# A change to a kernel

A Trainium2 kernel in raw Bass. Each change is traced through the code before it is run; then its result is given, and at the end why.

## The inputs

From the reference program:

~~~python
kernel_name = 'mk_flamingo_gated_d1_seqx_r2_b094e6'
~~~

The reference program's inputs, by name, type and shape:

~~~text
x: float32 [2, 1024, 2048]
ctx_4096: float32 [2, 2048, 2048]
g_xattn: float32 [1]
g_ffn: float32 [1]
L0_xattn_x1_scale: float32 [1]
L0_xattn_x1_zp: float32 [1]
L0_xattn_x2_scale: float32 [1]
L0_xattn_x2_zp: float32 [1]
L0_ffn_W_up: float32 [2048, 2048]
L0_ffn_gate_w: float32 [4, 2048]
L0_ffn_expert_bias: float32 [4]
L0_ffn_lora_A: float32 [4, 8, 2048]
L0_ffn_lora_B: float32 [4, 2048, 8]
~~~

## The kernel

This version passes the check below.

~~~python
import concourse.bass as bass
from concourse import mybir
from contextlib import ExitStack
F32, BF16, F16, I32, I16 = (mybir.dt.float32, mybir.dt.bfloat16, mybir.dt.float16, mybir.dt.int32,
                            mybir.dt.int16)
F32R = mybir.dt.float32r
ALU = mybir.AluOpType
ACT = mybir.ActivationFunctionType
AX = mybir.AxisListType
P = 128
MAGIC = float(2 ** 23)
EPS = 1e-5
HIGH = -4096
LINKS = 9
def build(nc, x, ctx, w, b_t, scal, out):
    ROWS, D = x.shape
    TILES = ROWS // P
    KT = D // P
    PER = TILES // 2
    NB = 512
    NCH = D // NB
    KG = 4
    CT = ctx.shape[0]
    CB = CT // 2
    E, R = 4, 8
    EXT = E + E * R
    ZR = 3 * E * R
    WC = D + EXT
    CUT = [0, 416, 832, 1248, 1666, WC]
    GROUP = 8
    XB = 5
    HEAD = 4
    LEAD = 3
    KEEP = 4
    BY_PE = 2
    HALF = KT // 2
    SPARE = 5
    YS = 2.0 ** 9
    WS = 2.0 ** 14
    UN = 1.0 / (YS * WS)
    x_t = x.rearrange("(t p) d -> t p d", p=P)
    w_t = w.rearrange("(n p) d -> n p d", p=P)
    o_t = out.rearrange("(t p) d -> t p d", p=P)
    wrow_d = nc.dram_tensor("w_back_row", (KT, P), F32).ap()
    h_t = nc.dram_tensor("h_scratch", (TILES - KEEP, P, D), F32).ap()
    order = [(t, n) for n in range(2) for t in range(LEAD)] + [(LEAD, 0), (LEAD, 1)] + [
        (t, n) for a in (0, 2) for n in range(2, NCH) for t in (a, a + 1)] + [
        (t, n) for t in range(HEAD, TILES) for n in range(NCH)]
    place = {tn: g for g, tn in enumerate(order)}
    ROT = (0, 1, 2, 3, 4, 7)
    es = ExitStack()
    with es:
        def sb(name, shape, dt):
            return es.enter_context(nc.sbuf_tensor(name, shape, dt))
        def sem(name):
            return es.enter_context(nc.semaphore(name))
        ARENA = 2 * KT * WC
        SHIFT = ARENA - CT * D
        arena = sb("arena", [P, ARENA], F16)
        X = sb("rows", [P, XB, D], F32)
        T = sb("normed", [P, WC], F32)
        HL = sb("halves", [P, 2, D], F16)
        YT = sb("rows_T", [P, 2, 2, KT, P], F16)
        S0 = sb("stage0", [P, WC], F32)
        with nc.sbuf_tensor("stage1", [P, WC], F32) as S1:
            pass
        Bst = sb("b_stack", [P, WC], F32R)[0:ZR, 0:D]
        Braw = S1[0:ZR, 0:D]
        WR = S0[:, 0:D]
        arena_bf = arena[:, :].bitcast(BF16)
        arena_i16 = arena[:, :].bitcast(I16)
        q1T = YT[:, :, :, :, :].rearrange("p a h k m -> p (a h k m)").bitcast(BF16).rearrange(
            "p (b k m) -> p b k m", b=4, k=KT)
        def q1(t):
            return HL[:, t % 2, :].bitcast(BF16)
        def q1_i16(t):
            return HL[:, t % 2, :].bitcast(I16)
        def Q(b, n, kt):
            a = SHIFT + ((b * NCH + n) * KT + kt) * NB
            return arena_bf[:, a:a + NB]
        def Qc(c, integer=False):
            a = SHIFT + c * D
            return (arena_i16 if integer else arena_bf)[:, a:a + D]
        def early(i):
            a = SHIFT + CB * D + i * 2 * D
            return arena[:, a:a + 2 * D].bitcast(F32)
        def W(kt, half, a=0, b=WC):
            return arena[:, (2 * kt + half) * WC + a:(2 * kt + half) * WC + b]
        stage = [S0[:, 0:D], S1[:, 0:D], early(6), early(7)]
        def ctx_stage(c):
            if c < CB:
                return c % 8, early(c % 8), c - 8
            i = (c - CB) % 4 if c < CB + 12 else (c - CB) % 2
            return 8 + i, stage[i], {2: 14, 3: 15}.get(i) if c < CB + 4 else (c - 4 if c < CB + 14 else c - 2)
        loads_c = [[k for k in range(CT) if ctx_stage(k)[0] == i] for i in range(12)]
        wbuf = [T, S0, S1]
        W_LOADS = [(n, n % 3) for n in range(HALF)] + [
            (8, 2), (9, 0), (10, 1), (11, 2), (12, 0), (13, 1), (14, 2), (15, 1)] + [
            (8, 2), (9, 1), (10, 0), (11, 2), (12, 1), (13, 0), (14, 2), (15, 1)]
        def w_loaded(i):
            return 16 * sum(1 for n, k in W_LOADS[:i + 1] if k == W_LOADS[i][1])
        NS = 10
        sc = sb("scal", [P, NS], F32)
        dv = sb("derived", [P, 25], F32)
        idb = sb("ident_bf", [P, P], BF16)
        idh = sb("ident_h", [P, P], F16)
        idf = sb("ident_f", [P, P], F32)
        d1 = sb("delta1_parts", [P, 3, P], BF16)
        bn = sb("bn", [P, 2, 4, 6], F32)
        ln = sb("ln", [P, 2, 12], F32)
        rsum = sb("rsum", [P, 2], F32)
        wsum = sb("wsum", [P, KT], F32)
        wp = sb("wpow", [P, KT], F32)
        wa = sb("wscale", [P, KT], F32)
        wc = sb("wback", [P, KT], F32)
        rt = sb("route", [P, 3, E], F32)
        prio = sb("prio", [P, E], F32)
        rm = sb("route_max", [P, 2], F32)
        z0 = sb("z", [P, E * R], F32)
        zb = sb("z_stack", [P, 3, E * R], F32)
        zT = sb("z_stack_T", [ZR, P], F32)
        names = ("rs1 rs2 nrs1 c1 c2 m1 m2 dl1 dl2 tx tf coef cd ce pm PM rPM sc2 gs dh ct").split()
        V = {n: dv[:, i:i + 1] for i, n in enumerate(names)}
        s1, z1, s2, z2, gx, gf = (sc[:, i:i + 1] for i in range(6))
        bias_row = sc[:, 6:6 + E]
        def L(u, name):
            i = "mean var ve sd u au bu rstd nmr qn qs qb".split().index(name)
            return ln[:, u % 2, i:i + 1]
        bank = [es.enter_context(nc.psum_tensor(f"bank{i}", [P, NB], F32)) for i in range(8)]
        TR = [bank[5][:, :], bank[6][:, :]]
        ZP = bank[7][0:ZR, 0:P]
        s_scal = sem("scal_loaded"); s_braw = sem("b_loaded"); s_bhi = sem("b_high")
        s_bst = sem("b_stack_ready")
        s_x = [sem(f"row_tile_loaded{i}") for i in range(XB + 1)]
        s_xg = [sem(f"row_tile_loaded_by_pool{i}") for i in range(XB)]
        s_hg = [sem(f"h_tile_stored{i}") for i in range(XB + 1)]
        s_x0 = [sem(f"first_tile_part_loaded{i}") for i in range(3)]
        s_st = [sem(f"out_tile_stored{i}") for i in range(XB)]
        s_c = [sem(f"ctx_loaded{i}") for i in range(12)]
        s_w = [sem(f"w_loaded{i}") for i in range(3)]
        s_id = sem("constants_made"); s_idb = sem("ident_bf_made"); s_d1 = sem("delta1_parts_made"); s_dv = sem("derived_step"); s_tanh = sem("tanh_done")
        s_pool = sem("pool_step")
        s_bn = sem("bn_done"); s_ag = sem("aggr_done"); s_ve = sem("var_eps"); s_sd = sem("sd_done")
        s_nt = sem("newton_step"); s_sb = sem("quant_scale_ready"); s_norm = sem("normed")
        s_qi = sem("q1_rounded"); s_q1 = sem("q1_ready"); s_xp = sem("x_corrected"); s_rs = sem("row_term")
        s_tr = sem("transposed"); s_ev = sem("transposes_out")
        s_evb = sem("second_half_out")
        s_mm = sem("chunk_done"); s_epi = sem("chunk_out")
        s_cr = sem("ctx_rounded"); s_q2 = sem("ctx_ready")
        s_sum = sem("w_abs_sum"); s_wp = sem("w_pow"); s_wa = sem("w_scale"); s_hi = sem("w_high")
        s_lo = sem("w_ready")
        s_pm = sem("pow_max"); s_PM = sem("pow_max_all")
        s_yh = sem("y_high"); s_yl = sem("y_low"); s_yt = sem("yT_group"); s_ye = sem("yT_out")
        s_wc = sem("w_back_scale"); s_wr0 = sem("w_back_row_parked"); s_wr = sem("w_back_row_loaded")
        s_dt = sem("y_transposed_by_dma")
        s_m2 = sem("chunk2_done"); s_dl = sem("delta_done"); s_rt = sem("route_step"); s_zs = sem("z_stack_ready")
        s_zt = sem("z_transposed"); s_ze = sem("zT_ready"); s_e2 = sem("chunk2_out")
        block = es.enter_context(nc.Block())
        def turn(u):
            if u >= TILES:
                u -= KEEP
            return u if u < SPARE else u - 1
        def slot(u):
            return XB if u == SPARE else turn(u) % XB
        loads = [u for u in range(2 * TILES) if not TILES <= u < TILES + KEEP]
        by_pool = [u for u in range(SPARE + 1, TILES)] + [TILES + KEEP]
        def count(u, among):
            return 16 * sum(1 for v in among if v <= u and slot(v) == slot(u))
        def Xc(u, a, b):
            return T[:, a:b] if u == SPARE else X[:, slot(u), a:b]
        def Xt(u):
            return Xc(u, 0, D)
        def loaded(u):
            if u in by_pool:
                return s_xg[slot(u)], count(u, by_pool)
            return s_x[slot(u)], count(u, [v for v in loads if v not in by_pool])
        def stored(u):
            if u < TILES:
                return s_hg[slot(u)], count(u, range(TILES - KEEP))
            return s_st[slot(u)], count(u, range(TILES, 2 * TILES))
        def former(u):
            return max(v for v in range(u) if slot(v) == slot(u) and not TILES - KEEP <= v < TILES)
        def rows_of(s):
            return TILES - KEEP + s if s < KEEP else s - KEEP
        @block.sync
        def _(sp):
            def row(u):
                if u >= TILES:
                    sp.wait_ge(*stored(former(u)))
                if u >= TILES:
                    sp.wait_ge(*stored(u - TILES - KEEP))
                    src = h_t[u - TILES - KEEP]
                else:
                    src = x_t[u]
                sp.dma_start(Xt(u), src).then_inc(s_x[slot(u)], 16)
            def ctx_tile(c):
                i, buf, frees = ctx_stage(c)
                if frees is not None and frees >= 0:
                    sp.wait_ge(s_cr, frees + 1)
                sp.dma_start(buf, ctx[c]).then_inc(s_c[i], 16)
            def load_w(i):
                n, k = W_LOADS[i]
                before = [j for j in range(i) if W_LOADS[j][1] == k]
                if not before:
                    if k:
                        sp.wait_ge(s_cr, CT)
                    else:
                        sp.wait_ge(*stored(SPARE))
                if before:
                    j = before[-1]
                    if HALF <= j < KT:
                        sp.wait_ge(s_sum, j + 1)
                    else:
                        sp.wait_ge(s_lo, j + 1 if j < HALF else j - HALF + 1)
                if i == KT + 2:
                    sp.wait_ge(s_yl, 1)
                sp.dma_start(wbuf[k][:, :], w_t[n]).then_inc(s_w[k], 16)
            sp.dma_start(sc[:, :], scal).then_inc(s_scal, 16)
            for i in range(3):
                sp.dma_start(Xc(0, i * 512, (i + 1) * 512), x_t[0, :, i * 512:(i + 1) * 512]).then_inc(s_x0[i], 16)
            sp.dma_start(Xc(0, 1536, D), x_t[0, :, 1536:D]).then_inc(s_x[0], 16)
            row(1)
            ctx_tile(0)
            ctx_tile(1)
            row(2)
            for c in range(2, 6):
                ctx_tile(c)
            row(3)
            ctx_tile(6)
            ctx_tile(7)
            for c in range(8, 14):
                ctx_tile(c)
            row(4)
            ctx_tile(14)
            ctx_tile(15)
            row(5)
            for c in range(16, CT):
                ctx_tile(c)
            for i in range(KT + 8):
                load_w(i)
            sp.wait_ge(s_lo, 15)
            sp.dma_start(Braw, b_t).then_inc(s_braw, 16)
            sp.wait_ge(s_wc, 1)
            sp.dma_start(wrow_d.rearrange("k p -> p k"), wc[:, :],
                         allow_slow_non_contiguous=True).then_inc(s_wr0, 16)
            sp.wait_ge(s_wr0, 16)
            sp.wait_ge(s_lo, KT)
            sp.dma_start(WR, wrow_d.rearrange("k p -> (k p)").unsqueeze(0).to_broadcast([P, D])).then_inc(s_wr, 16)
            for s in range(BY_PE, TILES):
                if s + 3 < TILES:
                    row(TILES + s + 3)
                sp.wait_ge(s_yl, s + 1)
                sp.wait_ge(s_m2, 5 * (s - 1))
                sp.dma_start_transpose(YT[:, s % 2].rearrange("p h k m -> p (h k) m"),
                                       HL[:, :, :].rearrange("p h d -> p (h d)")).then_inc(s_dt, 16)
        @block.gpsimd
        def _(pool):
            for m in (idb, idh, idf):
                nc.gpsimd.memset(m[:, :], 0.0).then_inc(s_pool, 1)
            pool.wait_ge(s_pool, 3)
            nc.gpsimd.affine_select(out=idb[:, :], in_=idb[:, :], compare_op=ALU.not_equal, fill=1.0, base=0,
                                    pattern=[[-1, P]], channel_multiplier=1).then_inc(s_idb, 1)
            for m in (idh, idf):
                nc.gpsimd.affine_select(out=m[:, :], in_=m[:, :], compare_op=ALU.not_equal, fill=1.0, base=0,
                                        pattern=[[-1, P]], channel_multiplier=1).then_inc(s_id, 1)
            for e in range(E):
                nc.gpsimd.memset(prio[:, e:e + 1], float(E - e)).then_inc(s_id, 1)
            nc.gpsimd.memset(d1[:, :, :], 0.0).then_inc(s_id, 1)
            def row(u):
                pool.wait_ge(*stored(former(u)))
                if u >= TILES:
                    pool.wait_ge(*stored(u - TILES - KEEP))
                    src = h_t[u - TILES - KEEP]
                else:
                    src = x_t[u]
                nc.gpsimd.dma_start(Xt(u), src).then_inc(s_xg[slot(u)], 16)
            def store(t):
                pool.wait_ge(s_epi, place[(t, NCH - 1)] + 1)
                nc.gpsimd.dma_start(h_t[t], Xt(t)).then_inc(s_hg[slot(t)], 16)
            store(0)
            store(1)
            row(6)
            row(7)
            store(2)
            store(3)
            row(8)
            row(9)
            store(4)
            store(5)
            row(10)
            store(6)
            for t in range(7, TILES - KEEP):
                store(t)
                row(t + 4)
            row(TILES + KEEP)
            pool.wait_ge(s_pm, 1)
            nc.gpsimd.partition_all_reduce(V["PM"], V["pm"], P, bass.bass_isa.ReduceOp.max).then_inc(s_PM, 1)
        @block.scalar
        def _(act):
            A = nc.scalar.activation
            def sqrt(u):
                act.wait_ge(s_ve, u + 1)
                A(L(u, "sd"), L(u, "ve"), ACT.Sqrt).then_inc(s_sd, 1)
            def quant(t):
                act.wait_ge(s_sb, t + 1)
                if t >= 2:
                    act.wait_ge(s_tr, 2 * (t - 1))
                A(q1_i16(t), Xt(t), ACT.Relu, bias=L(t, "qb"), scale=L(t, "qs")).then_inc(s_qi, 1)
                with act.If_ne(flag2, 0):
                    act.wait_ge(s_q1, t + 1)
                    if t >= 1:
                        act.wait_ge(s_tr, 2 * t)
                    A(q1(t + 1), q1(t), ACT.Identity, accum_out=rsum[:, 0:1]).then_inc(s_rs, 1)
                    act.wait_ge(s_rs, 2 * t + 1)
                    A(rsum[:, 1:2], rsum[:, 0:1], ACT.Identity, bias=V["ce"], scale=V["cd"]).then_inc(s_rs, 1)
                    act.wait_ge(s_rs, 2 * t + 2)
                    A(Xt(t), Xt(t), ACT.Identity, bias=rsum[:, 1:2]).then_inc(s_xp, 1)
                with act.Else():
                    act.sem_inc(s_xp, 1)
            def evac(t):
                for g in range(1 if t < HEAD else 2):
                    act.wait_ge(s_tr, 2 * t + g + 1)
                    if t >= 4:
                        act.wait_ge(s_mm, place[(t - 4, NCH - 1)] + 1)
                    A(q1T[:, t % 4, GROUP * g:GROUP * (g + 1), :].rearrange("p k m -> p (k m)"),
                      TR[g].bitcast(BF16), ACT.Copy).then_inc(s_ev, 1)
            def ctx_round(c):
                i, buf, frees = ctx_stage(c)
                act.wait_ge(s_c[i], 16 * (loads_c[i].index(c) + 1))
                if c >= CB:
                    act.wait_ge(s_cr, CB if c < CB + 12 else CB + 12)
                A(Qc(c, True), buf, ACT.Relu, bias=z2, scale=V["rs2"]).then_inc(s_cr, 1)
            def abs_sum(n):
                k = W_LOADS[n][1]
                act.wait_ge(s_w[k], w_loaded(n))
                dst = wbuf[k][:, :]
                if n < HALF:
                    act.wait_ge(s_mm, NCH * PER)
                    dst = arena[:, n * 2 * WC:(n + 1) * 2 * WC].bitcast(F32)
                A(dst, wbuf[k][:, :], ACT.Abs, accum_out=wsum[:, n:n + 1]).then_inc(s_sum, 1)
            def w_high(n):
                i = n if n < HALF else n + HALF
                k = W_LOADS[i][1]
                act.wait_ge(s_wa, n + 1 if n < HALF else KT)
                act.wait_ge(s_w[k], w_loaded(i))
                if n >= HALF:
                    act.wait_ge(s_mm, place[(TILES - 1, (n - HALF) // 2)] + 1)
                A(W(n, 0), wbuf[k][:, :], ACT.Identity, scale=wa[:, n:n + 1]).then_inc(s_hi, 1)
            def y_high(s):
                act.wait_ge(s_norm, s + 1)
                if s == 0:
                    act.wait_ge(s_tr, 2 * TILES)
                elif s <= BY_PE:
                    act.wait_ge(s_yt, 4 * s)
                    act.wait_ge(s_yl, s)
                else:
                    act.wait_ge(s_dt, 16 * (s - BY_PE))
                u = TILES + s
                if s < BY_PE:
                    A(HL[:, 0, :], Xt(u), ACT.Identity, bias=L(u, "nmr"), scale=L(u, "rstd")).then_inc(s_yh, 1)
                else:
                    A(HL[:, 0, :], T[:, 0:D], ACT.Identity, scale=L(u, "rstd")).then_inc(s_yh, 1)
            def z_out(s):
                act.wait_ge(s_zt, s + 1)
                if s >= 1:
                    act.wait_ge(s_dl, 5 * s)
                A(zT[:, :].bitcast(F32R), ZP, ACT.Copy).then_inc(s_ze, 1)
            def store2(s):
                u = TILES + s
                act.wait_ge(s_e2, 5 * (s + 1))
                act.dma_start(o_t[rows_of(s)], Xt(u)).then_inc(s_st[slot(u)], 16)
            def store_last(c0, c1):
                s = TILES - 1
                u = TILES + s
                a, b = max(CUT[c0] - EXT, 0), CUT[c1] - EXT
                act.wait_ge(s_e2, 5 * s + c1)
                act.dma_start(o_t[rows_of(s), :, a:b], Xc(u, a, b)).then_inc(s_st[slot(u)], 16)
            act.wait_ge(s_scal, 16)
            A(V["tx"], gx, ACT.Tanh).then_inc(s_tanh, 1)
            A(V["tf"], gf, ACT.Tanh).then_inc(s_tanh, 1)
            flag2 = act.alloc_register("delta2_bits")
            act.wait_ge(s_dv, 11)
            act.reg_load(flag2, V["dl2"][0:1, :].bitcast(I32))
            sqrt(0)
            quant(0)
            ctx_round(0)
            sqrt(1)
            evac(0)
            ctx_round(1)
            quant(1)
            ctx_round(2)
            sqrt(2)
            evac(1)
            quant(2)
            ctx_round(3)
            ctx_round(4)
            evac(2)
            ctx_round(5)
            sqrt(3)
            ctx_round(6)
            quant(3)
            ctx_round(7)
            ctx_round(8)
            evac(3)
            for c in range(9, 15):
                ctx_round(c)
            sqrt(4)
            ctx_round(15)
            quant(4)
            sqrt(5)
            ctx_round(16)
            quant(5)
            evac(4)
            for c in range(17, 20):
                ctx_round(c)
            def period(p, a, b, c):
                a()
                if p + 2 < TILES:
                    sqrt(p + 2)
                evac(p + 1)
                if p + 2 < TILES:
                    quant(p + 2)
                b()
                c()
            for p in range(4, 8):
                period(p, lambda: ctx_round(3 * p + 8), lambda: ctx_round(3 * p + 9), lambda: ctx_round(3 * p + 10))
            period(8, lambda: abs_sum(0), lambda: w_high(0), lambda: abs_sum(1))
            for p in range(9, 12):
                n = 2 * p - 17
                period(p, lambda: (w_high(n), abs_sum(n + 1)), lambda: w_high(n + 1), lambda: abs_sum(n + 2))
            period(12, lambda: (w_high(7), abs_sum(8)), lambda: abs_sum(9), lambda: abs_sum(10))
            period(13, lambda: abs_sum(11), lambda: abs_sum(12), lambda: abs_sum(13))
            period(14, lambda: abs_sum(14), lambda: (sqrt(TILES), abs_sum(15)), lambda: y_high(0))
            sqrt(TILES + 1)
            for n in range(8, 14):
                w_high(n)
            y_high(1)
            for n in range(14, KT):
                w_high(n)
            z_out(0)
            for s in range(1, TILES - 1):
                store2(s - 1)
                z_out(s)
                sqrt(TILES + s + 1)
                y_high(s + 1)
            store2(TILES - 2)
            z_out(TILES - 1)
            store_last(0, 4)
            store_last(4, 5)
            for i in range(XB):
                last = max(stored(u)[1] for u in range(TILES, 2 * TILES) if slot(u) == i)
                act.wait_ge(s_st[i], last + 16 if i == slot(2 * TILES - 1) else last)
        @block.vector
        def _(dve):
            v = nc.vector
            steps = [0]
            def step(ins):
                steps[0] += 1
                ins.then_inc(s_dv, 1)
                dve.wait_ge(s_dv, steps[0])
            dve.wait_ge(s_scal, 16)
            step(v.reciprocal(V["rs1"], s1))
            step(v.reciprocal(V["rs2"], s2))
            step(v.tensor_scalar(V["nrs1"], V["rs1"], -1.0, None, ALU.mult))
            for zz, c, m, dl in ((z1, "c1", "m1", "dl1"), (z2, "c2", "m2", "dl2")):
                step(v.tensor_scalar(V[c], zz, 0.0, 255.0, ALU.max, ALU.min))
                step(v.tensor_scalar(V[c], V[c], MAGIC, -MAGIC, ALU.add, ALU.add))
                step(v.tensor_scalar(V[m], V[c], -1.0, None, ALU.mult))
                step(v.tensor_tensor(V[dl], zz, V[c], ALU.subtract))
            def delta_parts():
                dve.wait_ge(s_id, 3 + E)
                step(v.tensor_scalar(V["ct"], V["dl1"], -1.0, None, ALU.mult))
                for i in range(3):
                    step(v.tensor_scalar(d1[:, i, :], d1[:, i, :], V["ct"], None, ALU.add))
                    if i < 2:
                        step(v.tensor_tensor(V["ct"], V["ct"], d1[:, i, 0:1], ALU.subtract))
                dve.sem_inc(s_d1, 1)
            def moments(u):
                if u < TILES + KEEP and u >= TILES:
                    source = (s_epi, place[(rows_of(u - TILES), NCH - 1)] + 1)
                else:
                    source = loaded(u)
                for i in range(4):
                    if u == 0 and i < 3:
                        dve.wait_ge(s_x0[i], 16)
                    elif i == 3 or u > 0:
                        dve.wait_ge(*source)
                    v.bn_stats(bn[:, u % 2, i, :], Xc(u, i * 512, (i + 1) * 512)).then_inc(s_bn, 1)
                dve.wait_ge(s_bn, 4 * (u + 1))
                v.bn_aggr(ln[:, u % 2, 0:2], bn[:, u % 2, :, :].rearrange("p a b -> p (a b)")).then_inc(s_ag, 1)
                dve.wait_ge(s_ag, u + 1)
                v.tensor_scalar(L(u, "ve"), L(u, "var"), EPS, None, ALU.add).then_inc(s_ve, 1)
            def newton(u, f):
                dve.wait_ge(s_sd, u + 1)
                v.reciprocal(L(u, "u"), L(u, "sd")).then_inc(s_nt, 1)
                dve.wait_ge(s_nt, 5 * u + 1)
                v.scalar_tensor_tensor(out=L(u, "au"), in0=L(u, "u"), scalar=L(u, "u"), in1=L(u, "ve"), op0=ALU.mult,
                                       op1=ALU.mult).then_inc(s_nt, 1)
                dve.wait_ge(s_nt, 5 * u + 2)
                v.tensor_scalar(L(u, "bu"), L(u, "au"), 0.5 * f, -1.5 * f, ALU.mult, ALU.add).then_inc(s_nt, 1)
                dve.wait_ge(s_nt, 5 * u + 3)
            def quant_scale(t):
                newton(t, 1.0)
                v.scalar_tensor_tensor(out=L(t, "qn"), in0=L(t, "u"), scalar=L(t, "bu"), in1=V["rs1"], op0=ALU.mult,
                                       op1=ALU.mult).then_inc(s_nt, 1)
                v.scalar_tensor_tensor(out=L(t, "qs"), in0=L(t, "u"), scalar=L(t, "bu"), in1=V["nrs1"], op0=ALU.mult,
                                       op1=ALU.mult).then_inc(s_nt, 1)
                dve.wait_ge(s_nt, 5 * t + 5)
                v.scalar_tensor_tensor(out=L(t, "qb"), in0=L(t, "mean"), scalar=L(t, "qn"), in1=z1, op0=ALU.mult,
                                       op1=ALU.add).then_inc(s_sb, 1)
            def norm(s):
                u = TILES + s
                newton(u, -YS)
                v.tensor_tensor(L(u, "rstd"), L(u, "u"), L(u, "bu"), ALU.mult).then_inc(s_nt, 1)
                dve.wait_ge(s_nt, 5 * u + 4)
                v.scalar_tensor_tensor(out=L(u, "nmr"), in0=L(u, "mean"), scalar=-1.0, in1=L(u, "rstd"), op0=ALU.mult,
                                       op1=ALU.mult).then_inc(s_nt, 1)
                dve.wait_ge(s_nt, 5 * u + 5)
                if s == 0:
                    dve.wait_ge(s_sum, 13)
                elif s == 1:
                    dve.wait_ge(s_lo, 14)
                else:
                    dve.wait_ge(s_yl, s)
                    dve.wait_ge(s_bst, 2)
                if s < BY_PE:
                    v.tensor_scalar(T[:, 0:D], Xt(u), L(u, "mean"), L(u, "rstd"), ALU.subtract,
                                    ALU.mult).then_inc(s_norm, 1)
                else:
                    dve.wait_ge(s_wr, 16)
                    v.scalar_tensor_tensor(out=T[:, 0:D], in0=Xt(u), scalar=L(u, "mean"), in1=WR, op0=ALU.subtract,
                                           op1=ALU.mult).then_inc(s_norm, 1)
            def clip(t):
                dve.wait_ge(s_qi, t + 1)
                v.tensor_scalar(q1(t), q1_i16(t), 255.0, V["m1"], ALU.min, ALU.add).then_inc(s_q1, 1)
            def epi(t, n):
                g = place[(t, n)]
                dve.wait_ge(s_xp, t + 1)
                dve.wait_ge(s_mm, g + 1)
                xs = Xc(t, n * NB, (n + 1) * NB)
                v.scalar_tensor_tensor(out=xs, in0=bank[ROT[g % 6]][:, :], scalar=V["coef"], in1=xs,
                                       op0=ALU.mult, op1=ALU.add).then_inc(s_epi, 1)
            def evac_second(t):
                dve.wait_ge(s_tr, 2 * t + 2)
                v.tensor_copy(q1T[:, t % 4, GROUP:2 * GROUP, :].rearrange("p k m -> p (k m)"),
                              TR[1].bitcast(BF16)).then_inc(s_evb, 1)
            def ctx_clip(c):
                dve.wait_ge(s_cr, c + 1)
                v.tensor_scalar(Qc(c), Qc(c, True), 255.0, V["m2"], ALU.min, ALU.add).then_inc(s_q2, 1)
            done = [0]
            def powers(a, b):
                dve.wait_ge(s_sum, b)
                pc, ac = wp[:, a:b], wa[:, a:b]
                v.tensor_scalar(pc, wsum[:, a:b], 2.0 ** -100, 2.0 ** 126, ALU.max, ALU.min).then_inc(s_wp, 1)
                dve.wait_ge(s_wp, done[0] + 1)
                v.tensor_scalar(pc.bitcast(I32), pc.bitcast(I32), 0x7F800000, None, ALU.bitwise_and).then_inc(s_wp, 1)
                dve.wait_ge(s_wp, done[0] + 2)
                v.reciprocal(ac, pc).then_inc(s_wp, 1)
                dve.wait_ge(s_wp, done[0] + 3)
                v.tensor_scalar(ac, ac, WS, None, ALU.mult).then_inc(s_wa, b - a)
                done[0] += 3
            def w_low(n):
                k = W_LOADS[n if n < HALF else n + HALF][1]
                dve.wait_ge(s_hi, n + 1)
                v.scalar_tensor_tensor(out=W(n, 1), in0=wbuf[k][:, :], scalar=wa[:, n:n + 1],
                                       in1=W(n, 0), op0=ALU.mult, op1=ALU.subtract).then_inc(s_lo, 1)
            def y_low(s):
                dve.wait_ge(s_yh, s + 1)
                if s < BY_PE:
                    if s >= 1:
                        dve.wait_ge(s_yt, 4 * s)
                    v.tensor_tensor(HL[:, 1, :], T[:, 0:D], HL[:, 0, :], ALU.subtract).then_inc(s_yl, 1)
                else:
                    v.scalar_tensor_tensor(out=HL[:, 1, :], in0=T[:, 0:D], scalar=L(TILES + s, "rstd"), in1=HL[:, 0, :],
                                           op0=ALU.mult, op1=ALU.subtract).then_inc(s_yl, 1)
            def yT_out(s, g):
                dve.wait_ge(s_yt, 4 * s + g + 1)
                if s < 2:
                    dve.wait_ge(s_mm, place[(13 if s == 0 else 15, NCH - 1)] + 1)
                src = TR[g % 2].bitcast(F16).rearrange("p (h a m) -> p h a m", h=2, a=4)
                dst = YT[:, s % 2, :, 4 * g:4 * g + 4, :]
                back = wc[:, 4 * g:4 * g + 4].unsqueeze(1).unsqueeze(3).to_broadcast([P, 2, 4, P])
                v.tensor_tensor(dst, src, back, ALU.mult).then_inc(s_ye, 1)
            def route(s):
                base = LINKS * s
                G = bank[0][:, 0:E]
                Z = bank[0][:, E:EXT]
                k = [0]
                def link(ins):
                    k[0] += 1
                    ins.then_inc(s_rt, 1)
                    dve.wait_ge(s_rt, base + k[0])
                dve.wait_ge(s_m2, 5 * s + 1)
                link(v.scalar_tensor_tensor(out=rt[:, 0, :], in0=G, scalar=V["sc2"], in1=bias_row,
                                            op0=ALU.mult, op1=ALU.add))
                link(v.tensor_reduce(rm[:, 0:1], rt[:, 0, :], AX.X, ALU.max))
                link(v.scalar_tensor_tensor(out=rt[:, 1, :], in0=rt[:, 0, :], scalar=rm[:, 0:1], in1=prio[:, :],
                                            op0=ALU.is_ge, op1=ALU.mult))
                link(v.tensor_reduce(rm[:, 1:2], rt[:, 1, :], AX.X, ALU.max))
                link(v.tensor_scalar(rt[:, 2, :], rt[:, 1, :], rm[:, 1:2], None, ALU.is_equal))
                link(v.tensor_tensor(z0[:, :].rearrange("p (e r) -> p e r", e=E), Z.rearrange("p (e r) -> p e r", e=E),
                                     rt[:, 2, :].unsqueeze(2).to_broadcast([P, E, R]), ALU.mult))
                if s >= 1:
                    dve.wait_ge(s_zt, s)
                for i in (0, 2):
                    link(v.tensor_scalar(zb[:, i, :].bitcast(I32), z0[:, :].bitcast(I32), HIGH, None,
                                         ALU.bitwise_and))
                link(v.tensor_tensor(zb[:, 1, :], z0[:, :], zb[:, 0, :], ALU.subtract))
                assert k[0] == LINKS
                dve.sem_inc(s_zs, 1)
            def b_stack():
                dve.wait_ge(s_braw, 16)
                dve.wait_ge(s_yl, 2)
                v.tensor_scalar(T[0:ZR, 0:D].bitcast(I32), Braw.bitcast(I32), HIGH, None,
                                ALU.bitwise_and).then_inc(s_bhi, 1)
                dve.wait_ge(s_bhi, 1)
                v.tensor_copy(Bst[0:64, :], T[0:64, 0:D]).then_inc(s_bst, 1)
                v.tensor_tensor(Bst[64:ZR, :], Braw[64:ZR, :], T[64:ZR, 0:D],
                                ALU.subtract).then_inc(s_bst, 1)
            def epi2(s, c):
                a, b = max(CUT[c], EXT), CUT[c + 1]
                dve.wait_ge(s_dl, 5 * s + c + 1)
                xs = Xc(s + TILES, a - EXT, b - EXT)
                v.scalar_tensor_tensor(out=xs, in0=bank[c][:, a - CUT[c]:b - CUT[c]], scalar=V["gs"], in1=xs,
                                       op0=ALU.mult, op1=ALU.add).then_inc(s_e2, 1)
            moments(0)
            quant_scale(0)
            moments(1)
            dve.wait_ge(s_tanh, 2)
            step(v.tensor_tensor(V["coef"], s1, s2, ALU.mult))
            step(v.tensor_tensor(V["coef"], V["coef"], V["tx"], ALU.mult))
            step(v.tensor_scalar(V["cd"], V["coef"], V["dl2"], -1.0, ALU.mult, ALU.mult))
            step(v.tensor_scalar(V["ce"], V["cd"], V["dl1"], -float(D), ALU.mult, ALU.mult))
            clip(0)
            ctx_clip(0)
            quant_scale(1)
            evac_second(0)
            ctx_clip(1)
            moments(2)
            clip(1)
            ctx_clip(2)
            quant_scale(2)
            evac_second(1)
            clip(2)
            ctx_clip(3)
            evac_second(2)
            ctx_clip(4)
            moments(3)
            ctx_clip(5)
            epi(0, 0)
            quant_scale(3)
            ctx_clip(6)
            epi(1, 0)
            ctx_clip(7)
            epi(2, 0)
            clip(3)
            evac_second(3)
            epi(0, 1)
            epi(1, 1)
            epi(2, 1)
            ctx_clip(8)
            ctx_clip(9)
            ctx_clip(10)
            delta_parts()
            epi(3, 0)
            ctx_clip(11)
            ctx_clip(12)
            epi(3, 1)
            ctx_clip(13)
            moments(4)
            ctx_clip(14)
            epi(0, 2)
            quant_scale(4)
            ctx_clip(15)
            epi(1, 2)
            moments(5)
            clip(4)
            epi(0, 3)
            quant_scale(5)
            ctx_clip(16)
            epi(1, 3)
            clip(5)
            epi(2, 2)
            ctx_clip(17)
            epi(3, 2)
            ctx_clip(18)
            epi(2, 3)
            ctx_clip(19)
            def w_pow(n):
                powers(n, n + 1)
            def period(p, a, b, c):
                epi(p - 1, 3)
                if p + 2 < TILES:
                    moments(p + 2)
                a()
                epi(p, 0)
                if p + 2 < TILES:
                    quant_scale(p + 2)
                epi(p, 1)
                b()
                if p + 2 < TILES:
                    clip(p + 2)
                epi(p, 2)
                c()
            def nothing():
                pass
            for p in range(4, 8):
                period(p, lambda: ctx_clip(3 * p + 8), lambda: ctx_clip(3 * p + 9), lambda: ctx_clip(3 * p + 10))
            period(8, lambda: w_pow(0), nothing, lambda: (w_low(0), w_pow(1)))
            for p in range(9, 12):
                n = 2 * p - 17
                period(p, lambda: w_low(n - 1) if n > 1 else None, lambda: (w_low(n), w_pow(n + 1)), lambda: w_pow(n + 2))
            period(12, lambda: w_low(6), lambda: w_low(7), nothing)
            period(13, nothing, nothing, nothing)
            def scales():
                powers(HALF, KT)
                dve.wait_ge(s_wa, KT)
                v.tensor_reduce(V["pm"], wp[:, :], AX.X, ALU.max).then_inc(s_pm, 1)
            period(14, lambda: moments(TILES), lambda: norm(0), scales)
            epi(14, 3)
            moments(TILES + 1)
            y_low(0)
            epi(15, 0)
            dve.wait_ge(s_PM, 1)
            step(v.reciprocal(V["rPM"], V["PM"]))
            step(v.tensor_scalar(wc[:, :], wp[:, :], V["rPM"], None, ALU.mult))
            dve.sem_inc(s_wc, 1)
            step(v.tensor_scalar(V["sc2"], V["PM"], UN, None, ALU.mult))
            step(v.tensor_tensor(V["gs"], V["sc2"], V["tf"], ALU.mult))
            w_low(8)
            epi(15, 1)
            yT_out(0, 0)
            yT_out(0, 1)
            epi(15, 2)
            yT_out(0, 2)
            yT_out(0, 3)
            epi(15, 3)
            for n in range(9, 14):
                w_low(n)
            norm(1)
            w_low(14)
            w_low(15)
            y_low(1)
            b_stack()
            route(0)
            for g in range(4):
                yT_out(1, g)
            for c in range(5):
                epi2(0, c)
            for s in range(1, TILES):
                route(s)
                if s + 1 < TILES:
                    moments(TILES + s + 1)
                    norm(s + 1)
                    y_low(s + 1)
                for c in range(5):
                    epi2(s, c)
        @block.tensor
        def _(pe):
            mmul = nc.tensor.matmul
            def half_out(t, g):
                if g and t < HEAD:
                    pe.wait_ge(s_evb, t + 1)
                else:
                    pe.wait_ge(s_ev, t + 1 if t < HEAD else HEAD + 2 * (t - HEAD) + g + 1)
            def transposes(t):
                pe.wait_ge(s_q1, t + 1)
                for g in range(2):
                    if t >= 1:
                        half_out(t - 1, g)
                    for i in range(GROUP):
                        k = GROUP * g + i
                        mm = nc.tensor.transpose(TR[g].bitcast(BF16)[:, i * P:(i + 1) * P],
                                                 q1(t)[:, k * P:(k + 1) * P], idb[:, :])
                    mm.then_inc(s_tr, 1)
            def column_term(bk, b, n):
                for i in range(3):
                    for kt in range(KT):
                        mm = mmul(bk, d1[:, i, :], Q(b, n, kt), start=False, stop=(i == 2 and kt == KT - 1),
                                  skip_group_check=True)
                return mm
            def part(t, n, k0, k1, slow):
                g = place[(t, n)]
                b = t // PER
                bk = bank[ROT[g % 6]][:, :]
                if k0 == 0 and g >= 6:
                    pe.wait_ge(s_epi, g - 5)
                for kt in range(KG * k0, KG * k1):
                    if kt % GROUP == 0 or kt == KG * k0:
                        half_out(t, kt // GROUP)
                    if (t < HEAD or t == PER) and kt % KG == 0:
                        pe.wait_ge(s_q2, (b * NCH + n) * KG + kt // KG + 1)
                    mm = mmul(bk, q1T[:, t % 4, kt, :], Q(b, n, kt), start=(kt == 0),
                              stop=(kt == KT - 1 and not slow), skip_group_check=True)
                if k1 == KG:
                    if slow:
                        if g == 0:
                            pe.wait_ge(s_d1, 1)
                        mm = column_term(bk, b, n)
                    mm.then_inc(s_mm, 1)
            def chunk(t, n, slow):
                part(t, n, 0, KG, slow)
            def stage1(slow):
                pe.wait_ge(s_idb, 1)
                transposes(0)
                part(0, 0, 0, 1, slow)
                part(0, 0, 1, 2, slow)
                transposes(1)
                part(1, 0, 0, 2, slow)
                part(0, 0, 2, 3, slow)
                part(1, 0, 2, 3, slow)
                transposes(2)
                part(2, 0, 0, 3, slow)
                for t in range(LEAD):
                    part(t, 0, 3, 4, slow)
                for k in range(3):
                    for t in range(LEAD):
                        part(t, 1, k, k + 1, slow)
                transposes(LEAD)
                for t in range(LEAD):
                    part(t, 1, 3, 4, slow)
                chunk(LEAD, 0, slow)
                chunk(LEAD, 1, slow)
                for a in (0, 2):
                    for n in range(2, NCH):
                        for t in (a, a + 1):
                            chunk(t, n, slow)
                    if a == 0:
                        transposes(HEAD)
                for t in range(HEAD, TILES):
                    for n in range(NCH):
                        chunk(t, n, slow)
                        if n == 0 and t + 1 < TILES:
                            transposes(t + 1)
                        if n == 1 and t == TILES - 1:
                            y_transposes(0, 0)
                            y_transposes(0, 1)
                        if n == 2 and t == TILES - 1:
                            y_transposes(0, 2)
                            y_transposes(0, 3)
            def y_transposes(s, g):
                if g == 0:
                    pe.wait_ge(s_yl, s + 1)
                if s == 0 and g < 2:
                    half_out(TILES - 1, g)
                else:
                    pe.wait_ge(s_ye, 4 * s + g - 1)
                for i in range(8):
                    h, k = i // 4, 4 * g + i % 4
                    mm = nc.tensor.transpose(TR[g % 2].bitcast(F16)[:, i * P:(i + 1) * P],
                                             HL[:, h, k * P:(k + 1) * P], idh[:, :])
                mm.then_inc(s_yt, 1)
            def products(s, c, kts, first):
                a, b = CUT[c], CUT[c + 1]
                for kt in kts:
                    for yh, wh in ((0, 0), (0, 1), (1, 0)):
                        mm = mmul(bank[c][:, 0:b - a], YT[:, s % 2, yh, kt, :], W(kt, wh, a, b),
                                  start=(first and kt == kts[0] and yh == 0 and wh == 0), stop=False,
                                  skip_group_check=True)
                return mm
            def lora(c):
                a, b = max(CUT[c], EXT), CUT[c + 1]
                mmul(bank[c][:, a - CUT[c]:b - CUT[c]], zT[:, :].bitcast(F32R), Bst[:, a - EXT:b - EXT],
                     start=False, stop=True, skip_group_check=True).then_inc(s_dl, 1)
            def z_transposes(s):
                pe.wait_ge(s_zs, s + 1)
                if s >= 1:
                    pe.wait_ge(s_ze, s)
                nc.tensor.transpose(ZP, zb[:, :, :].rearrange("p a b -> p (a b)"), idf[:, :]).then_inc(s_zt, 1)
            def free2(s, c):
                pe.wait_ge(s_e2, 5 * (s - 1) + c + 1)
            def tile2(s):
                if s < BY_PE:
                    pe.wait_ge(s_ye, 4 * s + 4)
                else:
                    pe.wait_ge(s_dt, 16 * (s - BY_PE + 1))
                for c in range(3):
                    free2(s, c)
                    products(s, c, range(KT), True).then_inc(s_m2, 1)
                    if c == 1:
                        z_transposes(s)
                pe.wait_ge(s_ze, s + 1)
                for c in range(3):
                    lora(c)
                free2(s, 3)
                products(s, 3, range(KT), True).then_inc(s_m2, 1)
                lora(3)
                free2(s, 4)
                products(s, 4, range(KT), True).then_inc(s_m2, 1)
                lora(4)
            flag1 = pe.alloc_register("delta1_bits")
            pe.wait_ge(s_dv, 7)
            pe.reg_load(flag1, V["dl1"][0:1, :].bitcast(I32))
            with pe.If_ne(flag1, 0):
                stage1(True)
            with pe.Else():
                stage1(False)
            LATE = 11
            pe.wait_ge(s_ye, 4)
            for kt in range(LATE):
                pe.wait_ge(s_lo, kt + 1)
                for c in range(5):
                    if kt == 0 and c < NCH:
                        pe.wait_ge(s_epi, NCH * (TILES - 1) + c + 1)
                    products(0, c, [kt], kt == 0)
            pe.wait_ge(s_lo, KT)
            for c in range(5):
                products(0, c, range(LATE, KT), False).then_inc(s_m2, 1)
                if c == 1:
                    y_transposes(1, 0)
                    y_transposes(1, 1)
                if c == 3:
                    z_transposes(0)
                    y_transposes(1, 2)
                    y_transposes(1, 3)
            pe.wait_ge(s_ze, 1)
            pe.wait_ge(s_bst, 2)
            for c in range(5):
                lora(c)
            for s in range(1, TILES):
                tile2(s)
def kernel(x, ctx_4096, g_xattn, g_ffn, L0_xattn_x1_scale, L0_xattn_x1_zp, L0_xattn_x2_scale, L0_xattn_x2_zp,
           L0_ffn_W_up, L0_ffn_gate_w, L0_ffn_expert_bias, L0_ffn_lora_A, L0_ffn_lora_B):
    import numpy as np
    import concourse.bacc as bacc
    from concourse.bass_utils import run_bass_kernel_spmd
    a = lambda v: np.asarray(v)
    B, S, D = x.shape
    E, R = L0_ffn_lora_A.shape[:2]
    arrays = {
        "x": a(x).reshape(B * S, D),
        "ctx": np.ascontiguousarray(a(ctx_4096).reshape(B, 4, 4, P, 4, 512).transpose(0, 4, 1, 3, 2, 5)).reshape(
            B * 16, P, D),
        "w": np.ascontiguousarray(np.concatenate(
            [a(L0_ffn_gate_w), a(L0_ffn_lora_A).reshape(E * R, D), a(L0_ffn_W_up)], axis=0).T),
        "b_t": np.ascontiguousarray(np.tile(a(L0_ffn_lora_B).transpose(0, 2, 1).reshape(E * R, D), (3, 1))),
        "scal": np.ascontiguousarray(np.tile(np.concatenate([a(v).reshape(-1) for v in (
            L0_xattn_x1_scale, L0_xattn_x1_zp, L0_xattn_x2_scale, L0_xattn_x2_zp, g_xattn, g_ffn,
            L0_ffn_expert_bias)])[None, :], (P, 1))),
    }
    nc = bacc.Bacc("TRN2", target_bir_lowering=False, num_devices=1, dynamic_dma_scratch_size=1024)
    aps = {n: nc.dram_tensor(f"in_{n}", v.shape, mybir.dt.from_np(v.dtype), kind="ExternalInput").ap()
           for n, v in arrays.items()}
    out = nc.dram_tensor("out_0", (B * S, D), F32, kind="ExternalOutput").ap()
    build(nc, **aps, out=out)
    r = run_bass_kernel_spmd(nc, [{f"in_{n}": v for n, v in arrays.items()}], core_ids=[0])
    return r.results[0]["out_0"].reshape(B, S, D)
~~~

## The check

Each version is built for the chip and then run in the instruction-level simulator with its race detector on. The run must end, and the outputs must be finite and agree with the reference within bounds. A version can fail by a data race, a semaphore race, a deadlock, NaN or inf, wrong values, a read of memory that it has not written, or a refusal by the build. The simulator fills memory that was never written with NaN and refuses most reads of bytes that still belong to an earlier tile. The race detector takes semaphore waits and drains, with what follows from them, as order. Queue order serves between TensorE's matmuls and transposes, except in the row-tile case below; on another engine it does not order a compute instruction's write after an earlier compute instruction's read, whatever the distance. It also counts as data races, when nothing orders them, two engines on one PSUM bank and 32-partition quadrant, reads included; two matmuls from different row tiles of one tiling mode into one bank and quadrant; and two Pool instructions in which different Q7 cores both read or both write the same 16 partitions, the cores being counted from each operand's start partition. A wait on an engine's compute instruction covers its earlier compute instructions. Most reads of SBUF or PSUM bytes last written under another tensor's name are refused, padding included.

## Change 1, to the kernel above

~~~diff
--- before.py
+++ after.py
@@ -33,6 +33,7 @@
     LEAD = 3
     KEEP = 4
     BY_PE = 2
+    BY_DMA = 10
     HALF = KT // 2
     SPARE = 5
     YS = 2.0 ** 9
@@ -152,7 +153,7 @@
         s_pm = sem("pow_max"); s_PM = sem("pow_max_all")
         s_yh = sem("y_high"); s_yl = sem("y_low"); s_yt = sem("yT_group"); s_ye = sem("yT_out")
         s_wc = sem("w_back_scale"); s_wr0 = sem("w_back_row_parked"); s_wr = sem("w_back_row_loaded")
-        s_dt = sem("y_transposed_by_dma")
+        s_xt = sem("q1_transposed_by_dma"); s_dt = sem("y_transposed_by_dma")
         s_m2 = sem("chunk2_done"); s_dl = sem("delta_done"); s_rt = sem("route_step"); s_zs = sem("z_stack_ready")
         s_zt = sem("z_transposed"); s_ze = sem("zT_ready"); s_e2 = sem("chunk2_out")
         block = es.enter_context(nc.Block())
@@ -236,7 +237,17 @@
             row(5)
             for c in range(16, CT):
                 ctx_tile(c)
-            for i in range(KT + 8):
+            def q1_transpose(t):
+                sp.wait_ge(s_q1, t + 1)
+                sp.wait_ge(s_mm, place[(t - 4, NCH - 1)] + 1)
+                sp.dma_start_transpose(q1T[:, t % 4], q1(t)).then_inc(s_xt, 16)
+            for i in range(3):
+                load_w(i)
+            for t in range(BY_DMA, TILES):
+                q1_transpose(t)
+                load_w(2 * (t - BY_DMA) + 3)
+                load_w(2 * (t - BY_DMA) + 4)
+            for i in range(15, KT + 8):
                 load_w(i)
             sp.wait_ge(s_lo, 15)
             sp.dma_start(Braw, b_t).then_inc(s_braw, 16)
@@ -303,12 +314,16 @@
                 A(L(u, "sd"), L(u, "ve"), ACT.Sqrt).then_inc(s_sd, 1)
             def quant(t):
                 act.wait_ge(s_sb, t + 1)
-                if t >= 2:
+                if t >= BY_DMA + 2:
+                    act.wait_ge(s_xt, 16 * (t - 1 - BY_DMA))
+                elif t >= 2:
                     act.wait_ge(s_tr, 2 * (t - 1))
                 A(q1_i16(t), Xt(t), ACT.Relu, bias=L(t, "qb"), scale=L(t, "qs")).then_inc(s_qi, 1)
                 with act.If_ne(flag2, 0):
                     act.wait_ge(s_q1, t + 1)
-                    if t >= 1:
+                    if t > BY_DMA:
+                        act.wait_ge(s_xt, 16 * (t - BY_DMA))
+                    elif t >= 1:
                         act.wait_ge(s_tr, 2 * t)
                     A(q1(t + 1), q1(t), ACT.Identity, accum_out=rsum[:, 0:1]).then_inc(s_rs, 1)
                     act.wait_ge(s_rs, 2 * t + 1)
@@ -349,7 +364,7 @@
             def y_high(s):
                 act.wait_ge(s_norm, s + 1)
                 if s == 0:
-                    act.wait_ge(s_tr, 2 * TILES)
+                    act.wait_ge(s_xt, 16 * (TILES - BY_DMA))
                 elif s <= BY_PE:
                     act.wait_ge(s_yt, 4 * s)
                     act.wait_ge(s_yl, s)
@@ -417,7 +432,8 @@
                 a()
                 if p + 2 < TILES:
                     sqrt(p + 2)
-                evac(p + 1)
+                if p + 1 < BY_DMA:
+                    evac(p + 1)
                 if p + 2 < TILES:
                     quant(p + 2)
                 b()
@@ -759,7 +775,9 @@
         def _(pe):
             mmul = nc.tensor.matmul
             def half_out(t, g):
-                if g and t < HEAD:
+                if t >= BY_DMA:
+                    pe.wait_ge(s_xt, 16 * (t - BY_DMA + 1))
+                elif g and t < HEAD:
                     pe.wait_ge(s_evb, t + 1)
                 else:
                     pe.wait_ge(s_ev, t + 1 if t < HEAD else HEAD + 2 * (t - HEAD) + g + 1)
@@ -830,7 +848,7 @@
                 for t in range(HEAD, TILES):
                     for n in range(NCH):
                         chunk(t, n, slow)
-                        if n == 0 and t + 1 < TILES:
+                        if n == 0 and t + 1 < BY_DMA:
                             transposes(t + 1)
                         if n == 1 and t == TILES - 1:
                             y_transposes(0, 0)
@@ -842,7 +860,7 @@
                 if g == 0:
                     pe.wait_ge(s_yl, s + 1)
                 if s == 0 and g < 2:
-                    half_out(TILES - 1, g)
+                    half_out(BY_DMA - 1, g)
                 else:
                     pe.wait_ge(s_ye, 4 * s + g - 1)
                 for i in range(8):
~~~

### Trace

1. The diff, in order.
   - `BY_DMA = 10` is new, and so is the semaphore `s_xt`.
   - SP: `q1_transpose(t)` for t = 10..15 reads `q1(t)` (`HL[:, t % 2]`), writes `q1T[:, t % 4]` and adds 16 to `s_xt`. W loads 3..14 are interleaved with these.
   - ACT `quant`: tiles 12 and up wait on `s_xt`. The flag2 branch waits on it from tile 11.
   - ACT `y_high(0)`: `s_xt >= 96`. `evac` runs only for tiles below 10.
   - PE: `half_out` for t >= 10 waits on `s_xt`, transposes stop at tile 9, and `y_transposes(0, g<2)` waits on `half_out(9, g)`.

2. Operands. Source `q1(t)` is [128, 2048] bf16 and destination `q1T[:, t % 4]` is [128, 16, 128] bf16 in SBUF. It is a 2-byte dtype, 128 partitions, issued from SP. The Trainium skill page on DMA allows a plain DMA transpose from SP with these properties. Block k of the destination gets columns 128k.. of the source, the same content that the PE path leaves. Legal.

3. Does `q1T[:, t % 4]` still have readers? For t = 10, slot 2 was read by tile 6, and `s_mm >= place[(6, 3)] + 1` closes that. For t = 15, slot 3 was tile 11's, and `place[(11, 3)] + 1` closes it. The ACT write of slot 2 for tile 6 precedes its matmuls through `s_ev`. Closed.

4. Counts on banks 5 and 6. `evac` now gives `s_ev` 4 + 2*6 = 16. `half_out(9, 0)` asks 4 + 10 + 0 + 1 = 15 and `half_out(9, 1)` asks 16. Both are reachable, and each covers the last evacuation of its bank. `s_tr` ends at 20. `quant(11)` asks `2 * 10 = 20` and the flag2 branch of tile 10 asks 20. No remaining wait asks for more. Closed.

5. Could the new SP order deadlock?
   - Loads 3 and 4 need `s_lo` 1 and 2, from `w_low(0)` in DVE period 8 and `w_low(1)` in period 9. `w_low(1)` comes before `clip(11)`.
   - Middle trip, t = 12: it needs `clip(12)` of period 10 and the matmuls of tile 8. Loads 7 and 8 need `s_lo` 5 and 6, from `w_low(4)` and `w_low(5)` in period 11, before `clip(13)`. `abs_sum(7)` in ACT period 11 comes after `quant(13)`, which needs `s_xt >= 32` and, in its flag2 branch, `s_xt >= 48`.
   - t = 13: loads 9 and 10 need `s_lo` 7 and 8, from period 12, before `clip(14)`.
   - Last, t = 15: it needs `clip(15)` of period 13. ACT runs `quant(15)` after `abs_sum(11)`, whose load follows transpose 14, and before `abs_sum(12)` and `abs_sum(13)`. Load 13 follows transpose 15 and is wanted only after `quant(15)`.

   No cycle appears.

6. HL reuse by the y path. `y_high(0)` writes `HL[:, 0]` after `s_xt >= 96`, which is all six transposes times 16. `y_low(0)` writes `HL[:, 1]` after `s_yh >= 1`, so it inherits that order. `yT_out(0, g)` overwrites q1T slots 0 and 1 after the matmuls of tile 13, which themselves waited for transposes 12 and 13. The maximum of `s_xt` is needed here, so this count is unambiguous.

7. The intermediate counts are different. PE waits `s_xt >= 16` before tile 10's matmuls, and `quant(12)` waits `s_xt >= 16` before overwriting `HL[:, 0]`. Is transpose 11 held back until transpose 10 has completed? Before transpose 11, SP executes these waits:
   - load 3: `s_lo >= 1`;
   - load 4: `s_lo >= 2`;
   - `s_q1 >= 12`;
   - `s_mm >= place[(7, 3)] + 1`.

8. Following each back:
   - `s_q1` 12 is `clip(11)`, which waits `s_qi >= 12`, i.e. `quant(11)`. Since 11 < `BY_DMA + 2`, that quant takes the `elif` and waits `s_tr >= 20`, PE transposes only.
   - The flag2 branch of tile 10 also uses `s_tr >= 20`, because `t > BY_DMA` is false. In tile 11 the flag2 wait on `s_xt >= 16` stands after `s_qi` has been incremented, so `clip(11)` does not inherit it.
   - `w_low(0)` and `w_low(1)` depend on `w_high` and W loads. No `s_xt` wait lies in front.
   - The matmuls of tile 7 come before PE's first `half_out(10, ..)`.

   Nothing makes transpose 11 wait for transpose 10.

9. Does one SP queue order them? The Trainium skill's page on DMA says completion is not FIFO per issuing engine, that each DMA's 16 comes as separate increments from its engines, and that two DMAs in flight on one semaphore can meet a wait before the first has landed. So `s_xt >= 16` can be met partly by transpose 11 while part of tile 10's q1T is unwritten. Different increments can meet this wait.

10. Is it only the first pair? Transpose 12 needs `clip(12)`, hence `quant(12)` and `s_xt >= 16`. Transpose 11 may still run when 12 issues, because `quant(12)` asks 16 rather than 32. The overlap therefore recurs up to transpose 14.

11. Do existing transposes share a semaphore this way? `s_dt` has one in flight: transpose s needs `s_yl >= s + 1`, hence `y_high(s)`, which waits for the full count of transpose s-1. Row, ctx and W loads use a semaphore per buffer. `s_xt` has neither property.

12. Weighing. Shapes, bank counts and SP order hold. The fault is the shared `s_xt` with two transposes unordered, in the program order of every run and independent of data. It is met at transpose 11 against PE's `s_xt >= 16`, before any final value. Stale q1T reads would be its consequence, so a data race is the second candidate. The forecast is a semaphore race.

Verdict before the run: it fails with a semaphore race (chance of passing: 8 in 100).

### Result

The version failed with a semaphore race.

~~~text
SemaphoreRace: SP (I-131) increments semaphore 182:q1_transposed_by_dma from 16 to 32 and is not ordered after PE (I-8453)'s wait for it >= 16, which can be met by SP (I-124) (incremented it to 16) and also by this update: on hardware the wait may pass after either.
~~~

## Trying a fix

Steps 7 to 9 found it: I-124 is transpose 10 (`s_xt` to 16), I-131 transpose 11 (16 to 32), and I-8453 PE's `half_out(10, ..)` wait. The repair tried here orders each transpose after the previous full count; a wait inside `q1_transpose` covers all five later ones.

~~~diff
--- before.py
+++ after.py
@@ -241,4 +241,6 @@
                 sp.wait_ge(s_q1, t + 1)
                 sp.wait_ge(s_mm, place[(t - 4, NCH - 1)] + 1)
+                if t > BY_DMA:
+                    sp.wait_ge(s_xt, 16 * (t - BY_DMA))
                 sp.dma_start_transpose(q1T[:, t % 4], q1(t)).then_inc(s_xt, 16)
             for i in range(3):
~~~

Every increment from transpose t now follows the increments that waits for 16 * (t - BY_DMA) counted, so the waits in PE and ACT are unambiguous. The new SP wait depends only on a transpose already issued, and that transpose waits on nothing further, so no cycle is added. Counts and the final 96 stay. Rereading periods 8 to 13, both flag2 paths included, finds no deadlock. A hidden second fault is the remaining risk, and a small one. Chance of passing: 90 in 100.

The patched version passed the check.

The run confirms that the wait added in `q1_transpose` removes the semaphore race and that SP's order with it ends without deadlock in the simulator; the patched version was not run on a chip. It is a cure. It gives up any overlap between neighbouring transposes, and the W loads behind a held transpose in SP's program wait with it. The q1 transposes stay on DMA from tile 10, and `s_dt` needs no mending.

## Why change 1 failed

The rule that decides the case comes from the message and the check: a wait must not be one that a later update, unordered with it, can also meet. An increment ordered after the increments that a `>=` wait counted is safe. Before the change `s_tr` and `s_ev` counted instructions of one engine each, PE and ACT, which rose in program order.

A chip could be harmed too (not run). The Trainium skill's DMA page says two DMAs in flight on one semaphore can meet a wait before the first has landed, and reports stale reads on trn2. Here the stale reads would be of parts of `q1T` for tile 10.

The trace in hindsight. The forecast was right. Step 8 decided it by tracing every wait before transpose 11 and finding that `quant(11)` takes the `s_tr` branch; step 9 supplied the partial increments. Recounting gives `s_ev` 16, `s_tr` 20, the `s_lo` needs of the loads, and 96 for `y_high(0)`, all as written. Step 2's "the same content that the PE path leaves" was stated without a layout rule; the patched version, which keeps that transpose, settles it for the simulator. Step 5's absence of a cycle is now borne out in the simulator as well: the patched version keeps the order of transposes and loads, adds a wait to it, and ended. Step 10's later overlaps were never reported, since the run stopped at the first, though they follow from the code; the patch's wait covers them too.

To carry over. When work moves to DMAs that share one counting semaphore, check for each intermediate wait that the next DMA's increment is ordered after that wait or after the increments it counted, through actual waits and not through the issuing queue; otherwise wait for the earlier DMA before issuing the next, or separate the semaphores of the DMAs in flight.
